# A change to a kernel

A Trainium2 kernel in Tile for eight cores. Each change is traced through the code before it is run; then its result is given, and at the end why.

## The inputs

From the reference program:

~~~python
kernel_name = 'mk_seq_postln_d1_jaxref_r8_39c0b5'
~~~

The reference program's inputs, by name, type and shape, before any split over the cores:

~~~text
L0_attn_x: bfloat16 [1, 2048, 128]
L0_attn_W_dq: bfloat16 [64, 128]
L0_attn_W_uq: bfloat16 [128, 64]
L0_attn_W_dkv: bfloat16 [64, 128]
L0_attn_W_uk: bfloat16 [128, 64]
L0_attn_W_uv: bfloat16 [128, 64]
L0_attn_W_o: bfloat16 [128, 128]
L0_ffn_w_router: bfloat16 [128, 8]
L0_ffn_wi: bfloat16 [8, 128, 512]
L0_ffn_wo: bfloat16 [8, 512, 128]
~~~

## The kernel

This version passes the check below.

~~~python
from concourse import mybir
import concourse.bass as bass
F32 = mybir.dt.float32
BF = mybir.dt.bfloat16
F16 = mybir.dt.float16
I32 = mybir.dt.int32
U32 = mybir.dt.uint32
ALU = mybir.AluOpType
AF = mybir.ActivationFunctionType
AX = mybir.AxisListType
ET = mybir.EngineType
RG = [list(range(8))]
SCALE = 8.0 ** -0.5
EPS = 1e-5
CAP = 80.0
HEAD = 155.0
TOP = 212.0
def input_shard_spec():
    return {"L0_attn_W_o": (("core_a", "core_b", "hbm"), None)}
def exchange(tc, o, i, **k):
    with tc.collective(replica_groups=RG, shared_outs=[o], sems=1) as cc:
        (r,) = cc.sems
        inc = cc.remote_dma_broadcast_einops(o, i, remote_sem=r, **k)
        cc.wait_inc(r, inc, acquire=[o])
def kernel(tc, ins, outs):
    nc = tc.nc
    with tc.sbuf_pool(name="const", bufs=1) as cp, tc.sbuf_pool(name="work", bufs=1) as wp, \
            tc.psum_pool(name="ps", bufs=1) as ps:
        with tc.manual_schedule(engines={ET.PE, ET.Activation, ET.DVE}):
            body(tc, nc, ins, outs[0], cp, wp, ps)
def body(tc, nc, ins, out, cp, wp, ps):
    x = ins["L0_attn_x"]
    V_, A_, T_, G_ = nc.vector, nc.scalar, nc.tensor, nc.gpsimd
    def sb(shape, dt, name):
        return cp.tile(shape, dt, name=name)
    def tmp(shape, dt, name, bufs=2):
        return wp.tile(shape, dt, name=name, tag=name, bufs=bufs)
    cnt = [0]
    def bank(i):
        return ps.tile([128, 512], F32, name=f"bank{i}", tag=f"bank{i}", bufs=1, offset=2048 * i)
    def pair():
        i = cnt[0] % 3
        cnt[0] += 1
        return i
    def stile():
        i = pair()
        return ps.tile([128, 2, 512], F32, name=f"pair{i}", tag=f"pair{i}", bufs=1, offset=4096 * i)
    def stwo():
        i = pair()
        return bank(2 * i), bank(2 * i + 1)
    def mtile():
        return bank(7)
    iop = sb([128, 1], I32, "iop")
    ioc = sb([128, 128], F32, "ioc")
    wuq = sb([128, 64], BF, "wuq")
    wuk = sb([128, 64], BF, "wuk")
    wuv = sb([128, 64], BF, "wuv")
    wdq = sb([64, 128], BF, "wdq")
    wdkv = sb([64, 128], BF, "wdkv")
    wo_s = sb([16, 128], BF, "wo_s")
    xt = sb([128, 2, 8, 128], BF, "xt")
    warm = sb([128, 128], BF, "warm")
    A_.preload_act_table_set("natural_log_exp_and_others")
    nc.sync.dma_start(out=wuq[:], in_=ins["L0_attn_W_uq"][:, :])
    nc.sync.dma_start(out=wuk[:], in_=ins["L0_attn_W_uk"][:, :])
    nc.sync.dma_start(out=wdq[:], in_=ins["L0_attn_W_dq"][:, :])
    nc.sync.dma_start(out=wdkv[:], in_=ins["L0_attn_W_dkv"][:, :])
    for hf in range(2):
        nc.sync.dma_start(out=xt[:, hf], in_=x[0, 1024 * hf:1024 * hf + 1024, :].rearrange("(p j) c -> p j c", j=8))
    V_.memset(warm[:], 0.5)
    G_.iota(iop[:], [[0, 1]], base=0, channel_multiplier=1)
    G_.iota(ioc[:], [[1, 128]], base=0, channel_multiplier=0, allow_small_or_imprecise_dtypes=True)
    G_.dma_start(out=wo_s[:], in_=ins["L0_attn_W_o"][:, :])
    G_.dma_start(out=wuv[:], in_=ins["L0_attn_W_uv"][:, :])
    pid_v = V_.partition_id()
    pid_g = G_.partition_id()
    pid_s = nc.sync.partition_id()
    iopf = sb([128, 1], F32, "iopf")
    V_.tensor_copy(iopf[:], iop[:])
    idf = sb([128, 128], F32, "idf")
    V_.tensor_scalar(idf[:], ioc[:], iopf[:, 0:1], None, ALU.is_equal)
    idb = sb([128, 128], BF, "idb")
    V_.tensor_copy(idb[:], idf[:])
    PH = sb([128, 4, 32], F16, "PH")
    PL = sb([128, 4, 32], F16, "PL")
    G_.memset(PH[:], 0.0)
    G_.memset(PL[:], 0.0)
    wdqs = sb([64, 16], F32, "wdqs")
    G_.tensor_copy(wdqs[:], wdq[:, bass.ds(pid_g * 16, 16)])
    wdkv32 = sb([64, 128], F32, "wdkv32")
    G_.tensor_copy(wdkv32[:], wdkv[:])
    CP = sb([128, 4, 4, 128], F16, "CP")
    G_.memset(CP[:, 1], 0.0)
    V = sb([128, 16, 2, 17], F32, "V")
    VB = sb([128, 16, 2, 17], BF, "VB")
    G_.memset(V[:, :, :, 8:16], 0.0)
    G_.memset(V[:, :, :, 16:17], 1.0)
    G_.memset(VB[:, :, :, 16:17], 1.0)
    qmi = sb([128, 1], I32, "qmi")
    V_.tensor_single_scalar(qmi[:], iop[:], 31, ALU.bitwise_and)
    qm = sb([128, 1], F32, "qm")
    V_.tensor_copy(qm[:], qmi[:])
    row0 = sb([128, 1], F32, "row0")
    t0 = sb([128, 1], F32, "t0")
    t1 = sb([128, 1], F32, "t1")
    mnk = sb([128, 1], F32, "mnk")
    mnq = sb([128, 1], F32, "mnq")
    idh = sb([128, 128], F16, "idh")
    hkm = sb([128, 2, 128], F16, "hkm")
    hm = sb([128, 2], F32, "hm")
    hbi = sb([128, 1], I32, "hbi")
    hb = sb([128, 1], F32, "hb")
    WSC = bank(6)
    def keep_warm(n, cols=512, dst=None):
        for _ in range(n):
            T_.matmul((WSC if dst is None else dst)[:, 0:cols], warm[:],
                      warm[:].unsqueeze(1).to_broadcast([128, cols // 128, 128]), start=True, stop=True)
    keep_warm(5)
    keep_warm(1, 128)
    m = mtile()
    T_.matmul(m[0:64, 0:128], wuq[:], idb[:], start=True, stop=True)
    T_.matmul(m[0:64, 128:192], wuq[:], wuk[:], start=True, stop=True)
    keep_warm(2)
    U = sb([64, 64], F32, "U")
    V_.tensor_copy(U[:], m[0:64, 128:192])
    uqs = sb([64, 16], BF, "uqs")
    V_.tensor_copy(uqs[:], m[0:64, bass.ds(pid_v * 16, 16)])
    V_.tensor_single_scalar(row0[:], qm[:], 0.0, ALU.is_equal)
    V_.tensor_single_scalar(t0[:], qm[:], 9.0, ALU.is_ge)
    V_.tensor_single_scalar(t1[:], qm[:], 17.0, ALU.is_ge)
    V_.tensor_single_scalar(hbi[:], iop[:], 5, ALU.logical_shift_right)
    V_.tensor_single_scalar(mnq[:], t1[:], -1.0, ALU.mult)
    V_.tensor_sub(mnk[:], t1[:], t0[:])
    V_.tensor_copy(hb[:], hbi[:])
    w = mtile()
    T_.matmul(w[0:64, 64:80], U[:], wdqs[:], start=True, stop=True)
    T_.matmul(w[:, 0:16], wdq[:], uqs[:], start=True, stop=True)
    keep_warm(1)
    kv = sb([64, 16], F32, "kv")
    V_.tensor_copy(kv[:], w[0:64, 64:80])
    V_.tensor_add(mnk[:], mnk[:], row0[:])
    for h in range(2):
        V_.tensor_single_scalar(hm[:, h:h + 1], hb[:], float(h), ALU.is_equal)
    V_.tensor_copy(idh[:], idf[:])
    T_.matmul(w[:, 16:32], wdkv32[:], kv[:], start=True, stop=True)
    w4 = w[:, 0:32].rearrange("p (g d) -> p g d", g=4).unsqueeze(2).to_broadcast([128, 4, 3, 8])
    PH4 = PH[:, :, 1:25].rearrange("p g (a d) -> p g a d", a=3)
    PL4 = PL[:, :, 1:25].rearrange("p g (a d) -> p g a d", a=3)
    V_.tensor_copy(PH4, w4)
    V_.tensor_tensor(PL4, w4, PH4, ALU.subtract)
    xT = sb([128, 2048], BF, "xT")
    def transpose_x(g, dst):
        hf, lo = g // 2, 64 * (g % 2)
        sv = dst.rearrange("c (p j) -> c j p", j=8)
        for j in range(8):
            T_.matmul(sv[:, j, :], xt[lo:lo + 64, hf, j, :], idb[lo:lo + 64, lo:lo + 64], start=True, stop=True)
    QA = sb([128, 2048], F16, "QA")
    KA = sb([128, 2048], F16, "KA")
    WT = {0: PH, 1: PL}
    def project(dst, qk, G):
        cols = slice(512 * G, 512 * G + 512)
        for n in range(2):
            for par in range(2):
                T_.matmul(dst[64 * par:64 * par + 64, :],
                          WT[n][:, 2 * qk:2 * qk + 2, :].rearrange("p h c -> p (h c)"), xT[:, cols],
                          start=n == 0, stop=n == 1)
    kxs = []
    def norm_a(blocks, nv):
        nb = len(blocks)
        for n_, blk in enumerate(blocks):
            T_.matmul(nv[:, 32 * n_:32 * n_ + 32], xT[:, 128 * blk:128 * blk + 128], PH[:, :, 1:9],
                      start=True, stop=True)
        sq = tmp([128, 8, 32], F32, "sq")
        return sq, nb
    def norm_b(sq, nb):
        n2 = tmp([128, 4, nb], F32, f"n2{nb}")
        V_.reduce_sum(n2[:].rearrange("p g b -> p b g"), sq[:, 0:nb].rearrange("p b (g d) -> p b g d", g=4), axis=AX.X)
        return n2
    def norm_c(n2, nb, nv):
        T_.matmul(nv[0:2 * nb, 256:384], n2[:, 2:4, :].rearrange("p h b -> p (h b)"), idf[:], start=True, stop=True)
        km = tmp([16, 1], F32, "km")
        V_.reduce_max(km[0:2 * nb], nv[0:2 * nb, 256:384], axis=AX.X)
        return km
    def norm_d(km, nb, nv):
        T_.matmul(nv[:, 384:384 + 2 * nb], km[0:2 * nb, 0:1].to_broadcast([2 * nb, 128]), idf[0:2 * nb, 0:2 * nb],
                  start=True, stop=True)
        kx = sb([128, 2], F32, f"kx{len(kxs)}")
        V_.reduce_max(kx[:], nv[:, 384:384 + 2 * nb].rearrange("p (h b) -> p h b", h=2), axis=AX.X)
        if kxs:
            V_.tensor_tensor(kx[:], kx[:], kxs[-1][:], ALU.max)
        kxs.append(kx)
    def norm_e(n2, nb):
        b9 = tmp([128, 8, 2], F32, "b9")
        V_.scalar_tensor_tensor(b9[:, 0:nb], n2[:, 0:2, :].rearrange("p h b -> p b h"), 9.05,
                                kxs[-1][:].unsqueeze(1).to_broadcast([128, nb, 2]), ALU.mult, ALU.mult)
        bi = tmp([128, 8, 2], I32, "bi")
        V_.tensor_single_scalar(bi[:, 0:nb], b9[:, 0:nb].bitcast(I32), 1, ALU.logical_shift_right)
        bs = tmp([128, 8, 2], I32, "bs")
        V_.tensor_single_scalar(bs[:, 0:nb], bi[:, 0:nb], 0x1FC00000, ALU.add)
        return bs
    def sample(G, hq, dst):
        for i in range(1 if G == 0 else 0, 4):
            T_.matmul(dst[:, 128 * i:128 * i + 128], hq[:, 128 * i:128 * i + 128], hkm[:, :, 0:64],
                      start=True, stop=True)
    def sample0(hq, dst):
        T_.matmul(dst[:, 0:256], hq[:, 0:128], hkm[:].rearrange("p h k -> p (h k)"), start=True, stop=True)
        for h in range(2):
            T_.matmul(dst[:, 128 * h:128 * h + 128], idb[:], negm[:], start=False, stop=True, skip_group_check=True)
    def ref_max(cm, dst, i0):
        V_.reduce_max(cm[:, i0:4].rearrange("p i h -> p (i h)"),
                      dst[:, 128 * i0:512].rearrange("p (i h k) -> p (i h) k", i=4 - i0, h=2), axis=AX.X)
    def ref_place(G, cm, bs, b0):
        i0 = 1 if G == 0 else 0
        cr = tmp([128, 4, 2], F32, "cr")
        V_.scalar_tensor_tensor(cr[:, i0:4], bs[:].bitcast(F32)[:, b0 + i0:b0 + 4, :], -3 * (TOP + HEAD), cm[:, i0:4],
                                ALU.add, ALU.max)
        if i0:
            V_.tensor_copy(cr[:, 0, :], cm[:, 0, :])
        V_.tensor_scalar(CP[:, G].rearrange("p i (a h z) -> p i a h z", a=2, h=2)[:, :, :, :, 0],
                         cr[:].unsqueeze(2).to_broadcast([128, 4, 2, 2]), -1.0 / 3, -HEAD, ALU.mult, ALU.add)
    def place_ref(G, dst):
        for i in range(4):
            T_.matmul(dst[:, 128 * i:128 * i + 128], CP[:, G, i, :], idh[:], start=False, stop=True,
                      skip_group_check=True)
    def low(dst, hi, mn, src):
        V_.scalar_tensor_tensor(dst, hi, mn[:, 0:1], src, ALU.mult, ALU.add)
    def hik(dst, src, act):
        if act:
            A_.activation(dst, src, AF.Identity, bias=row0[:, 0:1])
        else:
            V_.tensor_scalar(dst, src, row0[:, 0:1], None, ALU.add)
    def hiq(dst, src, act):
        if act:
            A_.activation(dst, src, AF.Copy)
        else:
            V_.tensor_copy(dst, src)
    def qc(G):
        return slice(512 * G, 512 * G + 512)
    WVh = sb([128, 16], F16, "WVh")
    WVl = sb([128, 16], F16, "WVl")
    woT = sb([128, 16], BF, "woT")
    kvv = sb([64, 16], F32, "kvv")
    def value_weights_a(m):
        T_.matmul(m[:, 0:16], wo_s[:], idb[0:16, 0:16], start=True, stop=True)
        A_.activation(woT[:], m[:, 0:16], AF.Copy)
    def value_weights_b(m):
        T_.matmul(m[0:64, 16:32], wuv[:], woT[:], start=True, stop=True)
        A_.activation(kvv[:], m[0:64, 16:32], AF.Copy)
    def value_weights_c(m):
        T_.matmul(m[:, 32:48], wdkv32[:], kvv[:], start=True, stop=True)
        A_.activation(WVh[:], m[:, 32:48], AF.Copy)
        V_.tensor_tensor(WVl[:], m[:, 32:48], WVh[:], ALU.subtract)
    negm = sb([128, 128], BF, "negm")
    negT = sb([128, 128], BF, "negT")
    hk0 = sb([128, 512], F16, "hk0")
    hk1 = sb([128, 512], F16, "hk1")
    hq0 = sb([128, 512], F16, "hq0")
    hq1 = sb([128, 512], F16, "hq1")
    bk0, bq1, bx0, bx1, bk1, bw = bank(0), bank(1), bank(2), bank(3), bank(4), bank(5)
    transpose_x(0, bx0[:])
    transpose_x(1, bx1[:])
    value_weights_a(bw)
    A_.activation(xT[:, 0:512], bx0[:], AF.Copy)
    V_.tensor_copy(xT[:, 512:1024], bx1[:])
    nv = WSC
    project(bk0[:], 1, 0)
    sq, nb = norm_a(range(8), nv)
    A_.activation(sq[:].rearrange("p b c -> p (b c)"), nv[:, 0:256], AF.Square)
    n2 = norm_b(sq, 8)
    project(bq1[:], 0, 1)
    for h in range(2):
        A_.activation(hkm[:, h, :], bk0[:, 0:128], AF.Copy, scale=hm[:, h:h + 1])
    hik(hk0[:], bk0[:], True)
    hiq(hq1[:], bq1[:], False)
    km = norm_c(n2, 8, nv)
    ms = mtile()
    sample(1, hq1, ms[:])
    norm_d(km, 8, nv)
    cm1 = tmp([128, 4, 2], F32, "cm")
    ref_max(cm1, ms, 0)
    bs = norm_e(n2, 8)
    ref_place(1, cm1, bs, 4)
    keep_warm(2, dst=bk1)
    value_weights_b(bw)
    keep_warm(2, dst=bk1)
    bx2, bx3 = bank(2), bank(3)
    transpose_x(2, bx2[:])
    transpose_x(3, bx3[:])
    A_.activation(xT[:, 1024:1536], bx2[:], AF.Copy)
    A_.activation(xT[:, 1536:2048], bx3[:], AF.Copy)
    keep_warm(2, dst=bk1)
    low(KA[:, qc(0)], hk0[:], mnk, bk0[:])
    place_ref(1, bq1[:])
    low(QA[:, qc(1)], hq1[:], mnq, bq1[:])
    value_weights_c(bw)
    project(bk1[:], 1, 1)
    hik(hk1[:], bk1[:], True)
    sel = sb([128, 18], F32, "sel")
    mT = sb([128, 128], F32, "mT")
    W15 = sb([128, 15, 128], BF, "W15")
    Wp = sb([128, 8, 128], BF, "Wp")
    onesb = sb([128, 128], BF, "onesb")
    epst = sb([128, 1], F32, "epst")
    wr = sb([128, 8], BF, "wr")
    wr32 = sb([128, 8], F32, "wr32")
    wrc = sb([128, 8], F32, "wrc")
    cen = sb([128, 128], F32, "cen")
    xo = sb([128, 2, 128], BF, "xo")
    wi = sb([128, 8, 512], BF, "wi")
    wo = sb([128, 8, 4, 128], BF, "wo")
    nc.sync.dma_start(out=xo[:], in_=x[0, :, :].rearrange("(T p r) c -> p T r c", T=2, r=8)[:, :, bass.ds(pid_s, 1), :])
    nc.sync.dma_start(out=wr[:], in_=ins["L0_ffn_w_router"][:, :])
    for hh in range(2):
        nc.sync.dma_start(out=wi[:, 4 * hh:4 * hh + 4, :],
                          in_=ins["L0_ffn_wi"][4 * hh:4 * hh + 4].rearrange("e h f -> h e f"))
        nc.sync.dma_start(out=wo[:, 4 * hh:4 * hh + 4, :, :],
                          in_=ins["L0_ffn_wo"][4 * hh:4 * hh + 4].rearrange("e (p f) h -> p e f h", f=4))
    G_.memset(CP[:, 0], 0.0)
    G_.tensor_scalar(mT[:], ioc[:], iopf[:, 0:1], None, ALU.is_ge)
    G_.memset(CP[:, 2:4], 0.0)
    G_.memset(epst[:], EPS)
    strict = sb([128, 128], BF, "strict")
    G_.tensor_scalar(strict[:], ioc[:], iopf[:, 0:1], None, ALU.is_gt)
    G_.tensor_copy(W15[:, 0:8, :], strict[:].unsqueeze(1).to_broadcast([128, 8, 128]))
    incl = sb([128, 128], BF, "incl")
    G_.tensor_copy(incl[:], mT[:])
    G_.tensor_copy(W15[:, 8:15, :], incl[:].unsqueeze(1).to_broadcast([128, 7, 128]))
    G_.tensor_copy(Wp[:].rearrange("p s q -> p (s q)"),
                   W15[:].rearrange("p s q -> p (s q)")[:, bass.ds(pid_g * 128, 1024)])
    G_.memset(onesb[:], 1.0)
    G_.tensor_copy(wr32[:], wr[:])
    G_.tensor_single_scalar(cen[:], idf[:], 1.0 / 128, ALU.subtract)
    tgt = sb([128, 1], F32, "tgt")
    def consts():
        V_.tensor_scalar(hbi[:], iop[:], 5, 1, ALU.logical_shift_right, ALU.bitwise_and)
        V_.tensor_copy(hb[:], hbi[:])
        V_.tensor_single_scalar(tgt[:], qm[:], 8.0, ALU.is_ge)
        V_.scalar_tensor_tensor(qm[:], tgt[:], -8.0, qm[:], ALU.mult, ALU.add)
        V_.scalar_tensor_tensor(tgt[:], hb[:], 9.0, qm[:], ALU.mult, ALU.add)
        V_.scalar_tensor_tensor(tgt[:], t1[:], -100.0, tgt[:], ALU.mult, ALU.add)
        V_.tensor_scalar(sel[:], ioc[:, 0:18], tgt[:, 0:1], None, ALU.is_equal)
    def router_const():
        m = mtile()
        T_.matmul(m[:, 0:8], cen[:], wr32[:], start=True, stop=True)
        V_.tensor_copy(wrc[:], m[:, 0:8])
    def values(b0, nb, m=None):
        m = mtile() if m is None else m
        for n_ in range(nb):
            blk = b0 + n_
            for n, W_ in enumerate((WVh, WVl)):
                T_.matmul(m[:, 16 * n_:16 * n_ + 16], xT[:, 128 * blk:128 * blk + 128], W_[:], start=n == 0, stop=n == 1)
        V_.tensor_copy(V[:, b0:b0 + nb, :, 0:8], m[:, 0:16 * nb].rearrange("p (b h d) -> p b h d", b=nb, h=2))
        G_.tensor_copy(VB[:, b0:b0 + nb, :, 0:8], V[:, b0:b0 + nb, :, 0:8])
        G_.tensor_tensor(VB[:, b0:b0 + nb, :, 8:16], V[:, b0:b0 + nb, :, 0:8], VB[:, b0:b0 + nb, :, 0:8], ALU.subtract)
    st = {}
    def late_q1(G):
        m = mtile()
        hq_ = tmp([128, 512], F16, "hql", 2)
        project(m[:], 0, G)
        hiq(hq_[:], m[:], False)
        st["hq%d" % G] = hq_
    def late_q2(G):
        m = mtile()
        project(m[:], 0, G)
        place_ref(G, m[:])
        low(QA[:, qc(G)], st["hq%d" % G][:], mnq, m[:])
    def late_k(G):
        m = mtile()
        hk_ = tmp([128, 512], F16, "hkl", 1)
        project(m[:], 1, G)
        hik(hk_[:], m[:], False)
        low(KA[:, qc(G)], hk_[:], mnk, m[:])
    def late_sample(G, bs_, b0):
        cm = tmp([128, 4, 2], F32, "cm")
        m = mtile()
        sample(G, st["hq%d" % G], m[:])
        ref_max(cm, m, 1 if G == 0 else 0)
        if G == 0:
            st["cm0"] = cm
        else:
            ref_place(G, cm, st["bs"] if bs_ is None else bs_, b0)
    def group0_sample0():
        m = mtile()
        sample0(st["hq0"], m)
        cm = st["cm0"]
        V_.reduce_max(cm[:, 0, :], m[:, 0:256].rearrange("p (h k) -> p h k", h=2), axis=AX.X)
        ref_place(0, cm, bs, 0)
    def key1():
        low(KA[:, qc(1)], hk1[:], mnk, bk1[:])
        V_.tensor_scalar(negm[:], ioc[:], iopf[:, 0:1], -1e30, ALU.is_gt, ALU.mult)
        V_.tensor_scalar(negT[:], ioc[:], iopf[:, 0:1], -1e30, ALU.is_lt, ALU.mult)
    def late_norm_a():
        m = WSC
        sq, nb = norm_a(range(8, 16), m[:])
        nqk = tmp([128, 256], F32, "nqk")
        V_.tensor_copy(nqk[:], m[:, 0:256])
        G_.tensor_tensor(sq[:].rearrange("p b c -> p (b c)"), nqk[:], nqk[:], ALU.mult)
        st["sq2"] = sq
    def late_norm_c():
        st["n2"] = norm_b(st["sq2"], 8)
        st["km"] = norm_c(st["n2"], 8, WSC)
    def late_norm_d():
        norm_d(st["km"], 8, WSC)
        st["bs"] = norm_e(st["n2"], 8)
        st["yt"] = bank(6)
        V_.memset(st["yt"][:], 0.0)
    def units(G):
        full = [[[(j, 0, 512, 0)], [(j + 1, 0, 512, 0)]] for j in range(0, 4 * G, 2)]
        return full + [[[(4 * G, 0, 512, 0)], [(4 * G + 1, 128, 384, 0)]],
                       [[(4 * G + 2, 256, 256, 0), (4 * G + 3, 384, 128, 256)]]]
    def scores(G, unit):
        ts = [stile() for _ in unit]
        for t, tile_ in zip(ts, unit):
            for (j, off, wdt, col) in tile_:
                for h in range(2):
                    r = 32 * (2 * (j % 2) * (len(tile_) == 1) + h)
                    T_.matmul(t[:, h, col:col + wdt], KA[r:r + 32, 128 * j:128 * j + 128],
                              QA[r:r + 32, 512 * G + off:512 * G + off + wdt], start=True, stop=True)
                if j == 0 and G == 0:
                    for h in range(2):
                        T_.matmul(t[:, h, 0:128], idb[:], negT[:], start=False, stop=True, skip_group_check=True)
        Ps = []
        for t, tile_ in zip(ts, unit):
            wtot = sum(c[2] for c in tile_)
            P = tmp([128, 2, 512], F32, "P", 9)
            A_.activation(P[:, :, 0:wtot], t[:, :, 0:wtot], AF.Exp, scale=SCALE)
            Ps.append(P)
        return Ps
    def mask(G, unit, Ps, last):
        for P, tile_ in zip(Ps, unit):
            for (j, off, wdt, col) in tile_:
                if j >= 4 * G and j > 0:
                    (V_ if last else G_).tensor_tensor(P[:, :, col:col + 128], P[:, :, col:col + 128],
                                                       mT[:].unsqueeze(1).to_broadcast([128, 2, 128]), ALU.mult)
    def halves(Ps):
        out_ = []
        for n_, P in enumerate(Ps):
            Lo = tmp([128, 2, 512], BF, "Lo", 6)
            (G_, V_)[n_].tensor_tensor(Lo[:], P[:], P[:].bitcast(BF)[:, :, 1::2], ALU.subtract)
            out_.append(Lo)
        return out_
    def pv(G, unit, Ps, Ls):
        yt = st["yt"]
        if Ls is None:
            for P, tile_ in zip(Ps, unit):
                for (j, off, wdt, col) in tile_:
                    for h in range(2):
                        r = 32 * (2 * (j % 2) + h)
                        T_.matmul(yt[r:r + 17, off:off + wdt], V[:, j, h, :], P[:, h, col:col + wdt],
                                  start=j < 2, stop=j >= 4 * G + 2)
            return
        for n_ in range(2):
            for P, Lo, tile_ in zip(Ps, Ls, unit):
                (j, off, wdt, col), = tile_
                for h in range(2):
                    r = 32 * (2 * (j % 2) + h)
                    src = Lo[:, h, :] if n_ else P[:].bitcast(BF)[:, h, 1::2]
                    T_.matmul(yt[r:r + 17, :], VB[:, j, h, :], src, start=j < 2 and n_ == 0, stop=False)
    Y = sb([128, 2, 8, 16], F32, "Y")
    def finish_a(G, last):
        ysb = tmp([128, 512], F32, "ysb")
        yt = st["yt"]
        if last:
            A_.activation(ysb[:], yt[:], AF.Copy)
        else:
            V_.tensor_copy(ysb[:], yt[:])
        if G == 1:
            V_.memset(yt[64:128, 0:128], 0.0)
        st["ysb"] = ysb
    def finish_b(G):
        b = G % 2
        ysb = st["ysb"]
        m = mtile()
        mv = m[:, 0:144].rearrange("p (s c) -> p s c", s=8)
        yv = ysb[:].rearrange("p (t s) -> p s t", s=8)
        for a in range(2):
            for S in range(8):
                p0 = 64 * b + 32 * a
                T_.matmul(mv[p0:p0 + 32, S, :], yv[:, S, 32 * a:32 * a + 32], sel[:], start=True, stop=True)
        rng = slice(64 * b, 64 * b + 64)
        mvh = mv[rng].rearrange("p s (h c) -> p s h c", h=2)
        rec = tmp([128, 8, 2], F32, "rec")
        V_.reciprocal(rec[rng], mvh[:, :, :, 8])
        yn = tmp([128, 8, 16], F32, "yn")
        V_.tensor_tensor(yn[rng].rearrange("p s (h d) -> p s h d", h=2), mvh[:, :, :, 0:8],
                         rec[rng].unsqueeze(3).to_broadcast([64, 8, 2, 8]), ALU.mult)
        exchange(tc, Y[rng, G // 2], yn[rng], rearrange="R p S c -> S p R c")
    def ln_stats(z, name):
        s6 = tmp([128, 6], F32, name + "s")
        V_.bn_stats(s6[:], z)
        mv = tmp([128, 2], F32, name + "m")
        V_.bn_aggr(mv[:], s6[:])
        lnv = tmp([128, 1], F32, name + "l")
        A_.activation(lnv[:], mv[:, 1:2], AF.Ln, bias=epst[:, 0:1])
        r = tmp([128, 1], F32, name + "r")
        A_.activation(r[:], lnv[:], AF.Exp, scale=-0.5)
        return mv, r
    def ln_apply(dst, z, mv, r):
        V_.tensor_scalar(dst, z, mv[:, 0:1], r[:, 0:1], ALU.subtract, ALU.mult)
    x1 = sb([128, 2, 128], F32, "x1")
    OUT = sb([128, 2, 128], BF, "OUT")
    ALLO = sb([128, 2, 8, 128], BF, "ALLO")
    mo = [dict(), dict()]
    def moe_z(T):
        z = tmp([128, 128], F32, "z")
        V_.tensor_add(z[:], Y[:, T].rearrange("p r c -> p (r c)"), xo[:, T, :])
        m = mtile()
        T_.matmul(m[:, 0:128], z[:], idf[:], start=True, stop=True)
        mo[T].update(z=z, zm=m)
    def moe_zT(T):
        zT = tmp([128, 128], F32, "zT")
        V_.tensor_copy(zT[:], mo[T]["zm"][:, 0:128])
        m = mtile()
        T_.matmul(m[:, 0:8], zT[:], wrc[:], start=True, stop=True)
        lg = tmp([128, 8], F32, "lg")
        V_.tensor_copy(lg[:], m[:, 0:8])
        mo[T]["lgs"] = lg
        mo[T]["lnm"], mo[T]["lnr"] = ln_stats(mo[T]["z"][:], "ln1")
    def moe_route(T):
        lg = mo[T]["lgs"]
        mx = tmp([128, 8], F32, "mx")
        ix = tmp([128, 8], U32, "ix")
        V_.max_with_indices(mx[:], ix[:], lg[:])
        ixf = tmp([128, 2], F32, "ixf")
        V_.tensor_copy(ixf[:], ix[:, 0:2])
        mk = tmp([128, 2, 8], BF, "mk")
        V_.tensor_tensor(mk[:], ioc[:, 0:8].unsqueeze(1).to_broadcast([128, 2, 8]),
                         ixf[:].unsqueeze(2).to_broadcast([128, 2, 8]), ALU.is_equal)
        MA = tmp([128, 8, 16], BF, "MA")
        exchange(tc, MA[:], mk[:].rearrange("p k e -> p (k e)"), repeat="R p c -> S p R c")
        ln_apply(x1[:, T, :], mo[T]["z"][:], mo[T]["lnm"], mo[T]["lnr"])
        m = mtile()
        T_.matmul(m[:, 0:128], x1[:, T, :], idf[:], start=True, stop=True)
        xTb = tmp([128, 128], BF, "xTb")
        if T == 1:
            A_.activation(xTb[:], m[:, 0:128], AF.Copy)
        else:
            V_.tensor_copy(xTb[:], m[:, 0:128])
        mo[T].update(MA=MA, mk=mk, mx=mx, xTb=xTb)
    def moe_gates(T):
        mx, mk, r = mo[T]["mx"], mo[T]["mk"], mo[T]["lnr"]
        nmx = tmp([128, 1], F32, "nmx")
        V_.tensor_scalar(nmx[:], mx[:, 0:1], r[:, 0:1], -1.0, ALU.mult, ALU.mult)
        ex = tmp([128, 8], F32, "ex")
        sm = tmp([128, 1], F32, "sm")
        A_.activation(ex[:], mx[:], AF.Exp, bias=nmx[:, 0:1], scale=r[:, 0:1], accum_out=sm[:])
        rs = tmp([128, 1], F32, "rs")
        V_.reciprocal(rs[:], sm[:])
        gt = tmp([128, 2], F32, "gt")
        V_.tensor_scalar(gt[:], ex[:, 0:2], rs[:, 0:1], None, ALU.mult)
        gm = tmp([128, 2, 8], F32, "gm")
        V_.tensor_tensor(gm[:], mk[:], gt[:].unsqueeze(2).to_broadcast([128, 2, 8]), ALU.mult)
        mo[T]["gm"] = gm
    def moe_pos(T):
        MA, gm = mo[T]["MA"], mo[T]["gm"]
        pos = mtile()
        for k in range(8):
            T_.matmul(pos[:, 0:16], Wp[:, k, :], MA[:, 7 - k, :], start=k == 0, stop=False)
        for k in range(8):
            T_.matmul(pos[:, 8:16], onesb[:], MA[:, k, 0:8], start=False, stop=k == 7)
        cb2 = tmp([128, 16], F32, "cb2")
        V_.scalar_tensor_tensor(cb2[:], pos[:, 0:16], CAP, gm[:].rearrange("p k e -> p (k e)"), ALU.is_lt, ALU.mult)
        cb = tmp([128, 8], F32, "cb")
        V_.tensor_add(cb[:], cb2[:, 0:8], cb2[:, 8:16])
        mo[T]["cb"] = cb
    def ffn_in(T, e, hp, act):
        for f in range(4):
            T_.matmul(hp[:, 128 * f:128 * f + 128], wi[:, e, f::4], mo[T]["xTb"][:], start=True, stop=True)
        hT = tmp([128, 512], BF, "hT", 6)
        if act:
            A_.activation(hT[:], hp, AF.Relu)
        else:
            V_.tensor_relu(hT[:], hp)
        mo[T]["h%d" % e] = hT
    def ffn_out(T, e, o):
        hT = mo[T]["h%d" % e]
        for f in range(4):
            T_.matmul(o, hT[:, 128 * f:128 * f + 128], wo[:, e, f, :], start=f == 0, stop=f == 3)
    def combine(T, e, o):
        if e == 0:
            mo[T]["acc"] = tmp([128, 128], F32, "acc")
        acc = mo[T]["acc"]
        V_.scalar_tensor_tensor(acc[:], o, mo[T]["cb"][:, e:e + 1], x1[:, T, :] if e == 0 else acc[:], ALU.mult, ALU.add)
    def moe_end(T):
        acc = mo[T]["acc"]
        mv, r = ln_stats(acc[:], "ln2")
        ln_apply(OUT[:, T, :], acc[:], mv, r)
        exchange(tc, ALLO[:, T], OUT[:, T, :], repeat="R p c -> S p R c")
        nc.sync.dma_start(out=out[0, 1024 * T:1024 * T + 1024, :].rearrange("(p r) c -> p (r c)", r=8),
                          in_=ALLO[:, T].rearrange("p r c -> p (r c)"))
    def ffn0_in(e):
        m = mtile()
        ffn_in(0, e, m[:], False)
    def ffn0_out(*es):
        m = mtile()
        for n_, e in enumerate(es):
            ffn_out(0, e, m[:, 128 * n_:128 * n_ + 128])
        for n_, e in enumerate(es):
            combine(0, e, m[:, 128 * n_:128 * n_ + 128])
    def L(f, *a):
        return lambda: f(*a)
    steps = [(G, u) for G in (1, 0, 2, 3) for u in units(G)]
    fills = {
        0: ([late_norm_a, key1, L(values, 0, 8)], [L(late_q1, 0)]),
        1: ([lambda: keep_warm(3, dst=mtile()), late_norm_c, L(late_sample, 0, bs, 0)], [late_norm_d, group0_sample0]),
        2: ([L(late_q2, 0)], [L(late_q1, 2)]),
        3: ([L(late_sample, 2, None, 0)], [L(late_k, 2)]),
        4: ([L(late_q2, 2)], [L(values, 8, 8), consts]),
        5: ([router_const], []),
        6: ([L(finish_b, 1)], [L(late_q1, 3)]),
        7: ([L(late_sample, 3, None, 4)], [L(late_k, 3)]),
        8: ([L(finish_b, 0)], [L(late_q2, 3)]),
        10: ([L(moe_z, 0)], [L(moe_zT, 0)]),
        11: ([L(moe_route, 0)], [L(moe_gates, 0)]),
        12: ([L(ffn0_in, 0)], [L(ffn0_in, 1)]),
        13: ([L(moe_pos, 0)], [L(ffn0_out, 0, 1)]),
        14: ([L(finish_b, 2)], [L(ffn0_in, 2)]),
        15: ([L(ffn0_in, 3)], [L(ffn0_out, 2, 3)]),
        16: ([L(ffn0_in, 4)], [L(ffn0_in, 5)]),
        17: ([L(ffn0_out, 4, 5)], [L(ffn0_in, 6)]),
        18: ([L(ffn0_in, 7)], [L(ffn0_out, 6, 7)]),
    }
    N = len(steps)
    split = {1, 7, 9, 13, 15, 17}
    Pq, Lq = {}, {}
    nxt = 0
    for k in range(N + 2):
        if k < N:
            Pq[k] = scores(*steps[k])
        if 0 < k <= N:
            p = k - 1
            mask(*steps[p], Pq[p], p >= N - 2)
            Lq[p] = halves(Pq[p]) if p in split else None
        for f in fills.get(k, ([], []))[0]:
            f()
        while nxt < N and nxt + (3 if nxt in split else 2) <= k:
            G, u = steps[nxt]
            pv(G, u, Pq.pop(nxt), Lq.pop(nxt))
            nxt += 1
            if nxt == N or steps[nxt][0] != G:
                finish_a(G, nxt == N)
        for f in fills.get(k, ([], []))[1]:
            f()
    finish_b(3)
    moe_end(0)
    keep_warm(6, dst=st["yt"])
    moe_z(1)
    moe_zT(1)
    moe_route(1)
    moe_gates(1)
    Oa, Ob = stwo()
    hp = [b_[:] for b_ in stwo() + stwo()]
    def o1(e):
        return (Oa if e < 4 else Ob)[:, 128 * (e % 4):128 * (e % 4) + 128]
    for e in range(4):
        ffn_in(1, e, hp[e], e % 2 == 0)
    ffn_out(1, 0, o1(0))
    ffn_out(1, 1, o1(1))
    ffn_in(1, 4, hp[0], True)
    ffn_in(1, 5, hp[1], False)
    ffn_out(1, 2, o1(2))
    ffn_out(1, 3, o1(3))
    ffn_in(1, 6, hp[2], True)
    ffn_in(1, 7, hp[3], False)
    moe_pos(1)
    for e in range(4, 8):
        ffn_out(1, e, o1(e))
    cb = mo[1]["cb"]
    tt = sb([128, 5, 128], F32, "tt")
    for e in range(3):
        A_.activation(tt[:, e, :], o1(e), AF.Copy, scale=cb[:, e:e + 1])
    V_.scalar_tensor_tensor(tt[:, 3, :], o1(3), cb[:, 3:4], x1[:, 1, :], ALU.mult, ALU.add)
    V_.tensor_scalar(tt[:, 4, :], o1(4), cb[:, 4:5], None, ALU.mult)
    V_.scalar_tensor_tensor(tt[:, 3, :], o1(5), cb[:, 5:6], tt[:, 3, :], ALU.mult, ALU.add)
    V_.scalar_tensor_tensor(tt[:, 4, :], o1(6), cb[:, 6:7], tt[:, 4, :], ALU.mult, ALU.add)
    V_.scalar_tensor_tensor(tt[:, 3, :], o1(7), cb[:, 7:8], tt[:, 3, :], ALU.mult, ALU.add)
    acc = tmp([128, 128], F32, "acc")
    V_.reduce_sum(acc[:], tt[:].rearrange("p e c -> p c e"), axis=AX.X)
    mo[1]["acc"] = acc
    moe_end(1)
~~~

## The check

Each version is built for the chip and then run in the instruction-level simulator with its race detector on. The run must end, and the outputs must be finite and agree with the reference within bounds. A version can fail by a data race, a semaphore race, a deadlock, NaN or inf, wrong values, a read of memory that it has not written, or a refusal by the build. The simulator fills memory that was never written with NaN and refuses most reads of bytes that still belong to an earlier tile. Tile gives a tile its slot at its first write; tiles of one tag take their slots in the order in which the code first writes them, while other ready work may be reordered; a deadlock over slots is found when the kernel is built. The race detector takes semaphore waits and drains, with what follows from them, as order. Queue order serves between TensorE's matmuls and transposes, except in the row-tile case below; on another engine it does not order a compute instruction's write after an earlier compute instruction's read, whatever the distance. It also counts as data races, when nothing orders them, two engines on one PSUM bank and 32-partition quadrant, reads included; two matmuls from different row tiles of one tiling mode into one bank and quadrant; and two Pool instructions in which different Q7 cores both read or both write the same 16 partitions, the cores being counted from each operand's start partition. A wait on an engine's compute instruction covers its earlier compute instructions. Most reads of SBUF or PSUM bytes last written under another tensor's name are refused, padding included.

## Change 1, to the kernel above

~~~diff
--- before.py
+++ after.py
@@ -256,45 +256,53 @@
     hk1 = sb([128, 512], F16, "hk1")
     hq0 = sb([128, 512], F16, "hq0")
     hq1 = sb([128, 512], F16, "hq1")
-    bk0, bq1, bx0, bx1, bk1, bw = bank(0), bank(1), bank(2), bank(3), bank(4), bank(5)
+    hk2 = sb([128, 512], F16, "hk2")
+    hq2 = sb([128, 512], F16, "hq2")
+    bk0, bq1, bx0, bx1, bx2, bx3 = bank(0), bank(1), bank(2), bank(3), bank(4), bank(5)
+    bw = mtile()
+    nv = WSC
     transpose_x(0, bx0[:])
     transpose_x(1, bx1[:])
     value_weights_a(bw)
     A_.activation(xT[:, 0:512], bx0[:], AF.Copy)
     V_.tensor_copy(xT[:, 512:1024], bx1[:])
-    nv = WSC
     project(bk0[:], 1, 0)
     sq, nb = norm_a(range(8), nv)
     A_.activation(sq[:].rearrange("p b c -> p (b c)"), nv[:, 0:256], AF.Square)
     n2 = norm_b(sq, 8)
     project(bq1[:], 0, 1)
+    transpose_x(2, bx2[:])
     for h in range(2):
         A_.activation(hkm[:, h, :], bk0[:, 0:128], AF.Copy, scale=hm[:, h:h + 1])
     hik(hk0[:], bk0[:], True)
     hiq(hq1[:], bq1[:], False)
+    transpose_x(3, bx3[:])
     km = norm_c(n2, 8, nv)
+    A_.activation(xT[:, 1024:1536], bx2[:], AF.Copy)
+    bk1 = bank(2)
+    project(bk1[:], 1, 1)
     ms = mtile()
     sample(1, hq1, ms[:])
     norm_d(km, 8, nv)
+    A_.activation(xT[:, 1536:2048], bx3[:], AF.Copy)
+    hik(hk1[:], bk1[:], True)
     cm1 = tmp([128, 4, 2], F32, "cm")
     ref_max(cm1, ms, 0)
     bs = norm_e(n2, 8)
     ref_place(1, cm1, bs, 4)
-    keep_warm(2, dst=bk1)
-    value_weights_b(bw)
-    keep_warm(2, dst=bk1)
-    bx2, bx3 = bank(2), bank(3)
-    transpose_x(2, bx2[:])
-    transpose_x(3, bx3[:])
-    A_.activation(xT[:, 1024:1536], bx2[:], AF.Copy)
-    A_.activation(xT[:, 1536:2048], bx3[:], AF.Copy)
-    keep_warm(2, dst=bk1)
+    b0_, bk2, b2_ = bank(3), bank(4), bank(5)
+    project(b0_[:], 0, 0)
+    hiq(hq0[:], b0_[:], True)
+    project(bk2[:], 1, 2)
+    hik(hk2[:], bk2[:], True)
     low(KA[:, qc(0)], hk0[:], mnk, bk0[:])
     place_ref(1, bq1[:])
     low(QA[:, qc(1)], hq1[:], mnq, bq1[:])
+    project(b2_[:], 0, 2)
+    hiq(hq2[:], b2_[:], True)
+    bw = mtile()
+    value_weights_b(bw)
     value_weights_c(bw)
-    project(bk1[:], 1, 1)
-    hik(hk1[:], bk1[:], True)
     sel = sb([128, 18], F32, "sel")
     mT = sb([128, 128], F32, "mT")
     W15 = sb([128, 15, 128], BF, "W15")
@@ -316,6 +324,8 @@
         nc.sync.dma_start(out=wo[:, 4 * hh:4 * hh + 4, :, :],
                           in_=ins["L0_ffn_wo"][4 * hh:4 * hh + 4].rearrange("e (p f) h -> p e f h", f=4))
     G_.memset(CP[:, 0], 0.0)
+    G_.tensor_scalar(negm[:], ioc[:], iopf[:, 0:1], -1e30, ALU.is_gt, ALU.mult)
+    G_.tensor_scalar(negT[:], ioc[:], iopf[:, 0:1], -1e30, ALU.is_lt, ALU.mult)
     G_.tensor_scalar(mT[:], ioc[:], iopf[:, 0:1], None, ALU.is_ge)
     G_.memset(CP[:, 2:4], 0.0)
     G_.memset(epst[:], EPS)
@@ -385,10 +395,9 @@
         cm = st["cm0"]
         V_.reduce_max(cm[:, 0, :], m[:, 0:256].rearrange("p (h k) -> p h k", h=2), axis=AX.X)
         ref_place(0, cm, bs, 0)
-    def key1():
+    def keys12():
         low(KA[:, qc(1)], hk1[:], mnk, bk1[:])
-        V_.tensor_scalar(negm[:], ioc[:], iopf[:, 0:1], -1e30, ALU.is_gt, ALU.mult)
-        V_.tensor_scalar(negT[:], ioc[:], iopf[:, 0:1], -1e30, ALU.is_lt, ALU.mult)
+        low(KA[:, qc(2)], hk2[:], mnk, bk2[:])
     def late_norm_a():
         m = WSC
         sq, nb = norm_a(range(8, 16), m[:])
@@ -402,8 +411,7 @@
     def late_norm_d():
         norm_d(st["km"], 8, WSC)
         st["bs"] = norm_e(st["n2"], 8)
-        st["yt"] = bank(6)
-        V_.memset(st["yt"][:], 0.0)
+        st["yt"] = WSC
     def units(G):
         full = [[[(j, 0, 512, 0)], [(j + 1, 0, 512, 0)]] for j in range(0, 4 * G, 2)]
         return full + [[[(4 * G, 0, 512, 0)], [(4 * G + 1, 128, 384, 0)]],
@@ -512,15 +520,12 @@
         V_.tensor_copy(zT[:], mo[T]["zm"][:, 0:128])
         m = mtile()
         T_.matmul(m[:, 0:8], zT[:], wrc[:], start=True, stop=True)
-        lg = tmp([128, 8], F32, "lg")
-        V_.tensor_copy(lg[:], m[:, 0:8])
-        mo[T]["lgs"] = lg
-        mo[T]["lnm"], mo[T]["lnr"] = ln_stats(mo[T]["z"][:], "ln1")
+        mo[T]["lgs"] = m
     def moe_route(T):
         lg = mo[T]["lgs"]
         mx = tmp([128, 8], F32, "mx")
         ix = tmp([128, 8], U32, "ix")
-        V_.max_with_indices(mx[:], ix[:], lg[:])
+        V_.max_with_indices(mx[:], ix[:], lg[:, 0:8])
         ixf = tmp([128, 2], F32, "ixf")
         V_.tensor_copy(ixf[:], ix[:, 0:2])
         mk = tmp([128, 2, 8], BF, "mk")
@@ -528,6 +533,7 @@
                          ixf[:].unsqueeze(2).to_broadcast([128, 2, 8]), ALU.is_equal)
         MA = tmp([128, 8, 16], BF, "MA")
         exchange(tc, MA[:], mk[:].rearrange("p k e -> p (k e)"), repeat="R p c -> S p R c")
+        mo[T]["lnm"], mo[T]["lnr"] = ln_stats(mo[T]["z"][:], "ln1")
         ln_apply(x1[:, T, :], mo[T]["z"][:], mo[T]["lnm"], mo[T]["lnr"])
         m = mtile()
         T_.matmul(m[:, 0:128], x1[:, T, :], idf[:], start=True, stop=True)
@@ -600,16 +606,17 @@
     def L(f, *a):
         return lambda: f(*a)
     steps = [(G, u) for G in (1, 0, 2, 3) for u in units(G)]
+    st["hq0"], st["hq2"] = hq0, hq2
     fills = {
-        0: ([late_norm_a, key1, L(values, 0, 8)], [L(late_q1, 0)]),
-        1: ([lambda: keep_warm(3, dst=mtile()), late_norm_c, L(late_sample, 0, bs, 0)], [late_norm_d, group0_sample0]),
-        2: ([L(late_q2, 0)], [L(late_q1, 2)]),
-        3: ([L(late_sample, 2, None, 0)], [L(late_k, 2)]),
-        4: ([L(late_q2, 2)], [L(values, 8, 8), consts]),
-        5: ([router_const], []),
-        6: ([L(finish_b, 1)], [L(late_q1, 3)]),
-        7: ([L(late_sample, 3, None, 4)], [L(late_k, 3)]),
-        8: ([L(finish_b, 0)], [L(late_q2, 3)]),
+        0: ([late_norm_a, keys12, L(values, 0, 8)], [L(late_sample, 0, bs, 0)]),
+        1: ([late_norm_c, group0_sample0], [late_norm_d]),
+        2: ([L(late_q2, 0)], [L(late_sample, 2, None, 0)]),
+        3: ([L(late_q2, 2)], [L(values, 8, 8), consts]),
+        4: ([router_const], [L(late_q1, 3)]),
+        5: ([L(late_k, 3)], []),
+        6: ([L(finish_b, 1)], [L(late_sample, 3, None, 4)]),
+        7: ([L(late_q2, 3)], []),
+        8: ([L(finish_b, 0)], []),
         10: ([L(moe_z, 0)], [L(moe_zT, 0)]),
         11: ([L(moe_route, 0)], [L(moe_gates, 0)]),
         12: ([L(ffn0_in, 0)], [L(ffn0_in, 1)]),
@@ -643,9 +650,11 @@
             f()
     finish_b(3)
     moe_end(0)
-    keep_warm(6, dst=st["yt"])
+    keep_warm(5, dst=st["yt"])
     moe_z(1)
+    keep_warm(1, dst=st["yt"])
     moe_zT(1)
+    keep_warm(4, dst=st["yt"])
     moe_route(1)
     moe_gates(1)
     Oa, Ob = stwo()
@@ -658,22 +667,22 @@
     ffn_out(1, 1, o1(1))
     ffn_in(1, 4, hp[0], True)
     ffn_in(1, 5, hp[1], False)
+    moe_pos(1)
     ffn_out(1, 2, o1(2))
     ffn_out(1, 3, o1(3))
     ffn_in(1, 6, hp[2], True)
     ffn_in(1, 7, hp[3], False)
-    moe_pos(1)
     for e in range(4, 8):
         ffn_out(1, e, o1(e))
     cb = mo[1]["cb"]
     tt = sb([128, 5, 128], F32, "tt")
-    for e in range(3):
-        A_.activation(tt[:, e, :], o1(e), AF.Copy, scale=cb[:, e:e + 1])
-    V_.scalar_tensor_tensor(tt[:, 3, :], o1(3), cb[:, 3:4], x1[:, 1, :], ALU.mult, ALU.add)
-    V_.tensor_scalar(tt[:, 4, :], o1(4), cb[:, 4:5], None, ALU.mult)
-    V_.scalar_tensor_tensor(tt[:, 3, :], o1(5), cb[:, 5:6], tt[:, 3, :], ALU.mult, ALU.add)
-    V_.scalar_tensor_tensor(tt[:, 4, :], o1(6), cb[:, 6:7], tt[:, 4, :], ALU.mult, ALU.add)
-    V_.scalar_tensor_tensor(tt[:, 3, :], o1(7), cb[:, 7:8], tt[:, 3, :], ALU.mult, ALU.add)
+    t0_ = tmp([128, 128], F32, "t0_")
+    for e in range(4):
+        A_.activation(t0_[:] if e == 0 else tt[:, e - 1, :], o1(e), AF.Copy, scale=cb[:, e:e + 1])
+    V_.scalar_tensor_tensor(tt[:, 3, :], o1(4), cb[:, 4:5], x1[:, 1, :], ALU.mult, ALU.add)
+    V_.scalar_tensor_tensor(tt[:, 4, :], o1(5), cb[:, 5:6], t0_[:], ALU.mult, ALU.add)
+    V_.scalar_tensor_tensor(tt[:, 3, :], o1(6), cb[:, 6:7], tt[:, 3, :], ALU.mult, ALU.add)
+    V_.scalar_tensor_tensor(tt[:, 4, :], o1(7), cb[:, 7:8], tt[:, 4, :], ALU.mult, ALU.add)
     acc = tmp([128, 128], F32, "acc")
     V_.reduce_sum(acc[:], tt[:].rearrange("p e c -> p c e"), axis=AX.X)
     mo[1]["acc"] = acc
~~~

### Trace

1. The diff, in order.
 a. Head: new SBUF tiles `hk2`, `hq2`; `bx2, bx3` move to banks 4 and 5; `bw` becomes `mtile()` (bank 7), taken twice; `bk1` moves from bank 4 to `bank(2)`; `b0_, bk2, b2_` are banks 3, 4, 5; projections for groups 0 and 2 move here; the `keep_warm(2, dst=bk1)` calls go.
 b. `negm`, `negT` move from DVE to Pool.
 c. `key1` becomes `keys12`, which reads `bk1` and `bk2`.
 d. `late_norm_d`: `st["yt"] = WSC`, with no new bank 6 tile and no memset.
 e. `moe_zT` hands over the PSUM tile as `lgs`; `ln_stats` moves into `moe_route`.
 f. `fills` is rescheduled; `st["hq0"], st["hq2"]` are preset.
 g. Tail: the `keep_warm` calls are split, `moe_pos(1)` comes earlier, and the last sum is regrouped through `t0_`.

2. Bank 7 in the head. The first writes run: `m`, `w`, `bw` (`value_weights_a`), `ms` (`sample`), second `bw` (`value_weights_b`). The first `bw` is last read by the `woT` activation, before `sample(1, hq1, ms[:])`. `ms` is last read by `ref_max(cm1, ms, 0)`, before `value_weights_b`. The second `bw` has columns 16:32 and 32:48 written before they are read. Each tile is finished before the next one's first write.

3. Banks 2 to 5 in the head. `bx0` is last read by the copy to `xT[:, 0:512]`, ahead of `project(bk1[:], 1, 1)`. `bx1` is last read by the DVE copy, ahead of `project(b0_[:], 0, 0)`. `bx2` is read by the copy to `xT[:, 1024:1536]` before `project(bk2[:], 1, 2)`, and `bx3` by the next copy before `project(b2_[:], 0, 2)`. Inside the head the succession is clean. Two tiles stay live past it: `bk1` in bank 2 and `bk2` in bank 4, both awaiting `keys12`.

4. When are banks 2 and 4 taken again? `stile()` uses `offset=4096 * i` with a 4096-byte row, so pair 0 is banks 0 and 1, pair 1 is banks 2 and 3, and pair 2 is banks 4 and 5. `cnt` starts at 0, and only `stile` and `stwo` advance it. The head calls neither.

 At k = 0, `steps[0]` is group 1 with `units(1)[0] = [[(0, 0, 512, 0)], [(1, 0, 512, 0)]]`. Two tiles mean two `stile()` calls, pair 0 and pair 1. The j = 1 matmuls write `t[:, h, 0:512]` for h = 0 and 1, which are banks 2 and 3.

 At k = 1 the unit has j = 2 and 3 and takes pairs 2 and 0. At k = 2 it takes pairs 1 and 2.

5. Does `bk1` die before pair 1 is written? Its last reader is in `keys12`:
 `low(KA[:, qc(1)], hk1[:], mnk, bk1[:])`.
 The loop body first runs `Pq[k] = scores(*steps[k])` and only then the first fill list. So at k = 0 the code writes pair 1 first and reads `bk1` afterwards. Before the change `bk1` lay in bank 4, which pair 2 takes only at k = 1, after `key1`. `bk2` now has that safe position; `bk1` does not.

6. Could DVE still perform the read while PE waits for bank 2? The order at k = 0 gives:
 - PE: the pair 0 matmuls, the pair 1 matmuls, then `norm_a(range(8, 16), m[:])` into `WSC`.
 - DVE: in `late_norm_a`, `V_.tensor_copy(nqk[:], m[:, 0:256])`, then in `keys12` the `low` that reads `bk1`.

 PE, ACT and DVE are under `tc.manual_schedule(engines={ET.PE, ET.Activation, ET.DVE})`, whose name and use mean that these queues keep the written order. The pair 1 matmuls need bank 2 released, hence `low`. On DVE `low` stands behind the `nqk` copy. That copy needs the `norm_a` matmuls, which stand behind pair 1 on PE. The cycle is: pair 1 → `low` → `nqk` copy → `norm_a` → pair 1. It does not depend on timing. The Trainium skill's tensor engine page says that matmuls start and complete in program order and that only weight loads are pulled ahead, so `norm_a` cannot pass on the chip either.

7. Would it come out as something else, such as a read of another tile's bytes? That needs pair 1 to be written over `bk1` while a reader is outstanding. A slot is given at the first write and freed only after every accessor of the old tile, so the write is held instead. How overlapping tags with explicit offsets are tied together is not printed, but banks and pairs share these bytes throughout the passing code.

8. `yt = WSC`. `finish_a` copies all 128 rows, and `pv` writes only 17 rows per quadrant. Rows 17 to 31 hold finite `keep_warm` and norm values under the same tile. `sel` is zero there, because `t1` adds -100 to `tgt`. For j < 2 `start` clears the bits in each of the four quadrants, and for group 0 the memset of `yt[64:128, 0:128]` remains. The first `pv` is at k = 2, after `late_norm_d` at k = 1. The dropped memset does no damage.

9. Pool masks. `negm` and `negT` are SBUF tiles built from `ioc` and `iopf`, also SBUF, so the operands are legal for Pool. `negm` is read at k = 1 and `negT` at k = 4, after their writer in the code.

10. `lgs = m`. `max_with_indices` reads `lg[:, 0:8]` from PSUM, and the matmul wrote those columns. The next `mtile()` comes later inside `moe_route`. For T = 0 no bank 7 use falls between the second fill at k = 10 and the first at k = 11. For T = 1 the `keep_warm` between goes to `yt`.

11. Fills. `late_q2(2)` at k = 3 follows `late_sample(2, None, 0)` at k = 2, which uses `st["bs"]` from k = 1. `late_q2(0)` at k = 2 precedes step 4. `late_k(3)` at k = 5 and `late_q2(3)` at k = 7 precede step 12. The producers come in time.

12. Tail. Experts 0 to 3 go to `t0_` and `tt` rows 0 to 2; row 3 gathers 4, 6 and `x1`; row 4 gathers 5, 7 and `t0_`. Every term occurs once. `moe_pos(1)` in bank 7 collides with nothing in pairs 0 to 2.

13. Weighing. The remaining places close; the cycle of step 6 is met on every schedule that keeps the written queue order, and it concerns slots, so the build should find it. The forecast is a deadlock over bank 2 between `scores` at k = 0 and `keys12`. The remaining doubt is the handling of overlapping tags, which could turn it into a refused read.

Verdict before the run: it deadlocks (chance of passing: 6 in 100).

### Result

The version deadlocked.

~~~text
concourse.bass_interp.DeadlockException: Deadlock detected!
Tile pair1_387 (needed by I-390, InstMatmult from kernel.py::425) is waiting for a slot of tag 'pair1' (without tag= or offset=, a tile's tag is its name) of pool 'ps' (bufs=1); live tiles on the bytes of that tag's free slots: bank2_290.
If tiles on the same bytes must be live at the same time, give one of them other bytes, for example with offset= or a larger ring window.
Core 0, ins I-391, InstMatmult from kernel.py::425 deadlocked waiting for instruction I-390, InstMatmult from kernel.py::425 to start in instruction I-391
Core 0, ins I-395, InstActivation from kernel.py::434 deadlocked waiting for instruction I-390, InstMatmult from kernel.py::425 to complete in instruction I-395
Core 0, ins I-395, InstActivation from kernel.py::434 deadlocked waiting for instruction I-391, InstMatmult from kernel.py::425 to complete in instruction I-395
Core 0, ins I-396, InstMatmult from kernel.py::171 deadlocked waiting for instruction I-391, InstMatmult from kernel.py::425 to start in instruction I-396
Core 0, ins I-397, InstMatmult from kernel.py::171 deadlocked waiting for instruction I-396, InstMatmult from kernel.py::171 to start in instruction I-397
Core 0, ins I-398, InstMatmult from kernel.py::171 deadlocked waiting for instruction I-396, InstMatmult from kernel.py::171 to start in instruction I-398
Core 0, ins I-399, InstMatmult from kernel.py::171 deadlocked waiting for instruction I-398, InstMatmult from concourse/kernel
~~~

## Trying a fix

Step 6 found this cycle: `pair1_387`, needed by I-390, waits for live `bank2_290`, which is `bk1`; `norm_a` I-396 stands behind I-391. A repair must read `bk1` before `scores` at k = 0. `bk2` keeps bank 4 until k = 1 and may stay.

~~~diff
--- before.py
+++ after.py
@@ -299,4 +299,5 @@
     place_ref(1, bq1[:])
     low(QA[:, qc(1)], hq1[:], mnq, bq1[:])
+    low(KA[:, qc(1)], hk1[:], mnk, bk1[:])
     project(b2_[:], 0, 2)
     hiq(hq2[:], b2_[:], True)
@@ -397,5 +398,4 @@
         ref_place(0, cm, bs, 0)
     def keys12():
-        low(KA[:, qc(1)], hk1[:], mnk, bk1[:])
         low(KA[:, qc(2)], hk2[:], mnk, bk2[:])
     def late_norm_a():
~~~

In the head the moved `low` needs only `mnk`, `hk1` and `bk1`, all produced earlier, so bank 2 is released before PE reaches pair 1. No tile, byte or arithmetic is added. `bk2` is released by `keys12` at k = 0, ahead of pair 2 at k = 1. The reused `WSC`, the Pool masks and the PSUM logits were never run to completion, and a fault hidden there is the remaining risk; the recount finds none. Chance of passing: 87 in 100.

The patched version passed the check.

The run confirms that reading `bk1` in the head ends the deadlock, and the rest of the change then passes; the patched version was not run on a chip. The patch cures the fault and gives up only the later place of this `low` on DVE. "A repair must read `bk1` before `scores` at k = 0" is too strong: by step 6, calling `keys12` before `late_norm_a` would likely break the cycle too, which no run tested. Nor does the patch make sure that bank 2 is released before PE reaches pair 1: PE may arrive first and wait, but the moved `low` no longer stands behind anything that waits for pair 1.

## Why change 1 failed

The deciding rule comes from the message: a tile gets no slot while another tag's tile is live on the same bytes. With it goes the code's fixed order on PE and DVE. The DVE half of the ring is not among the printed lines; it follows from the code, and the repair, which moves one DVE line alone and passes, agrees with it.

In the passing kernel `bk1` was bank 4, first taken by pair 2 at k = 1, after `key1`.

On a chip. The build stops while the instructions are being ordered, so no program exists and nothing reaches a chip.

The trace in hindsight. Steps 4 to 6 decided it, and they hold. Recounted, k = 0 takes pairs 0 and 1, k = 1 pairs 2 and 0, k = 2 pairs 1 and 2, as written.

Step 7 left open how overlapping tags are tied together; the message settles it, since it looks for live tiles on the bytes and not under the tag. Step 6 read the fixed queue order from the name `manual_schedule`, an inference; the printed PE waits agree, and the DVE waits are not printed. The places closed in steps 8 to 12 are unchanged by the repair, and the patched version ran with them.

To carry over. When a tile is moved to other bytes, as here to another PSUM bank, find the next tile on those bytes, under whatever tag, and its first write. Then check that no last use of the moved tile stands, on its own fixed queue, behind work that waits for that write, directly or through other queues.
